# A change to a kernel

A Trainium2 kernel in raw Bass. Each change is traced through the code before it is run; then its result is given, and at the end why.

## The inputs

The reference program's inputs, by name, type and shape:

~~~text
L0_attn_x: float32 [16, 256, 128]
L0_attn_gamma_in: float32 [128]
L0_attn_Wq: float32 [128, 1024]
L0_attn_Wk: float32 [128, 1024]
L0_attn_Wv: float32 [128, 1024]
L0_attn_gnn_w: float32 [2, 64, 64]
L0_attn_gnn_b: float32 [2, 64]
L0_attn_lin_w: float32 [64, 64]
L0_attn_lin_b: float32 [64]
L0_attn_Wo: float32 [1024, 128]
L0_attn_gamma_out: float32 [128]
L0_ffn_norm_weight: float32 [128]
L0_ffn_router_weight: float32 [8, 128]
L0_ffn_gate_up_weight: float32 [8, 704, 128]
L0_ffn_down_weight: float32 [8, 128, 352]
L0_ffn_residual_alpha: float32 []
~~~

## The kernel

This version passes the check below. Parts that the changes do not touch are left out, as marked.

~~~python
from contextlib import ExitStack
import concourse.bass as bass
from concourse import mybir
P = 128
BATCHES, TOKENS, DIM = 16, 256, 128
HEADS, DHEAD = 16, 64
PAIRS = HEADS // 2
TILES = TOKENS // P
HD = HEADS * DHEAD
ALL = BATCHES * TOKENS
EXPERTS, HID = 8, 352
SORTED = BATCHES - 2
# ... lines 13 to 16 left out
SIDE = TILES * CHOICES
ROOM = SORTED * TILES
STEPS = SORTED * SIDE + EXPERTS
# ... lines 20 to 22 left out
CLEAR = 8
CHUNKS = [(c, min(P, HID - c)) for c in range(0, HID, P)]
NC = len(CHUNKS)
# ... lines 26 to 35 left out
        self.sem, self.per = sem, per
    def wait(self, engine, turn, k):
        engine.wait_ge(self.sem, turn * self.per + k)
def build_program(nc, x, wq, wk, wv, wvT, gnn_w, gnn_b, lin_wT, lin_b, wo, gamma_in, gamma_out,
                  norm_w, routerT, guT, downT, alpha, slots, out):
    ctx = ExitStack()
    attn = ExitStack()
    def sb(name, shape, dt=f32, where=ctx):
        return where.enter_context(nc.sbuf_tensor(name, shape, dt))
    def sem(name):
        return ctx.enter_context(nc.semaphore(name))
    with ctx:
        bank = [ctx.enter_context(nc.psum_tensor(f"bank{i}", [P, 512], f32)) for i in range(8)]
        x_all = sb("x_all", [P, BATCHES * TILES, DIM])
        y_all = sb("y_all", [P, BATCHES * TILES, DIM])
        ident = sb("ident", [P, P])
        half = sb("half", [P, TILES])
# ... lines 53 to 58 stand in the diff
        gin = sb("gin", [P, 1])
        yb = sb("yb", [P, 1])
        yT = sb("yT", [P, TOKENS])
# ... lines 62 to 66 left out
        t4 = sb("t4", [P, TILES, DIM])
        z4 = sb("z4", [P, TILES, DIM])
        sq4 = sb("sq4", [P, TILES, DIM])
# ... lines 70 to 74 left out
        iot = sb("iot", [P, EXPERTS])
# ... lines 76 to 80 left out
        eq_bf = sb("eq_bf", [P, SIDE + 1, EXPERTS], bf16)
        zero = sb("zero", [P, CLEAR * DIM])
        comb = sb("comb", [P, BT, EXPERTS])
        before_bf = sb("before_bf", [P, P], bf16)
        ones_bf = sb("ones_bf", [P, P], bf16)
        first_row = sb("first_row", [P, EXPERTS])
        next_row = sb("next_row", [P, EXPERTS])
# ... lines 88 to 91 left out
        tile_from = sb("tile_from", [P, ROOM])
        step_no = sb("step_no", [P, STEPS])
        upto = sb("upto", [P, EXPERTS, EXPERTS])
# ... lines 95 to 108 left out
        def at(name, shape, dt=f32):
            return sb(name, shape, dt, attn)
        raw = at("raw", [P, 3, HD])
        wvt = at("wvt", [P, PAIRS, P])
        linT = at("linT", [P, P])
        maskf = at("maskf", [P, P])
        before_f = at("before_f", [P, P])
        w_hi = at("w_hi", [P, 2, HD], f32r)
        w_lo = at("w_lo", [P, 2, HD], f32r)
        v_hi = at("v_hi", [P, HD], f32r)
        v_lo = at("v_lo", [P, HD], f32r)
# ... lines 120 to 124 left out
        kT = at("kT", [P, 2, 2, TOKENS])
# ... lines 126 to 136 left out
        wo_sb = at("wo_sb", [P, PAIRS, P])
        gw = at("gw", [P, 2, P])
        gb = at("gb", [P, 2])
        cy_hi = at("cy_hi", [P, P], f32r)
        cy_lo = at("cy_lo", [P, P], f32r)
        lwo = at("lwo", [P, PAIRS, P])
        ident_bf = at("ident_bf", [P, P], bf16)
        mask = at("mask", [P, 2, P], bf16)
        idw = at("idw", [P, 2 * P])
# ... lines 146 to 160 left out
        dn = sb("dn", [P, EXPERTS, NC, DIM])
# ... lines 162 to 164 left out
        shT = sb("shT", [P, 2, NC, P])
        zt = sb("zt", [P, 2, BLOCK], f32r)
        zout = sb("zout", [P, UNROLL, DIM])
        got = sb("got", [P, UNROLL, CHOICES, DIM])
# ... lines 169 to 178 stand in the diff
        a_xt = Signal(sem("a_xt"), 1)
        d_xt = Signal(sem("d_xt"), 1)
# ... lines 181 to 188 left out
        p_deg = Signal(sem("p_deg"), PAIRS)
# ... lines 190 to 222 left out
        d_fin, w_out = sem("d_fin"), sem("w_out")
        def xt(t):
# ... lines 225 to 231 stand in the diff
        TABLES = 11
        LOGITS, PLACES = slice(0, TILES * EXPERTS), slice(0, (SIDE + 1) * EXPERTS)
# ... lines 234 to 237 left out
        def live(g, i):
            return not isinstance(g, int) or 0 <= step(g, i) < STEPS
# ... lines 240 to 243 left out
        block = ctx.enter_context(nc.Block())
        @block.sync
# ... lines 246 to 273 stand in the diff
                if e >= 2:
                    sp.wait_ge(k_gu, 2 * (e - 1))
                sp.dma_start(raw_gu[:, e % 2, :], guT[e]).then_inc(w_gu[e % 2], 16)
            def rows_of(regs, g):
                if isinstance(g, int) and not 0 <= g < GROUPS:
                    return None
                sp.load(regs, step_row[0:1, bass.ds(g * UNROLL, UNROLL)])
                return [sp.snap(r, min_val=0, max_val=SLOT_ROWS - P) for r in regs]
            def load(g, i, row):
                if live(g, i - UNROLL):
                    s_tz.wait(sp, step(g, i - UNROLL), 1)
                sp.dma_start(zin[:, i, :], slots[bass.ds(row, P), :]).then_inc(w_zin[i].sem, 16)
            def store(g, i, row):
                d_zout.wait(sp, step(g, i), 1)
                sp.dma_start(slots[bass.ds(row, P), :], zout[:, i, :]).then_inc(w_zout[i].sem, 16)
# ... lines 289 to 296 left out
            store_reg = [sp.alloc_register(f"store_row{i}") for i in range(UNROLL)]
            sp.wait_ge(d_tab, TABLES)
            for g in range(2):
                sorted_group(g)
            with sp.Fori(2, GROUPS) as g:
# ... lines 302 to 305 left out
            for t in range(0, ROOM, BT):
                sp.wait_ge(d_fin, 2 * (t + BT))
                sp.dma_start(ov[:, t:t + BT, :], x_all[:, t:t + BT, :]).then_inc(w_out, 16)
            sp.wait_ge(d_acc, EXPERTS)
            sp.dma_start(ov[:, ROOM:, :], acc[:, :, :]).then_inc(w_out, 16)
# ... lines 311 to 342 stand in the diff
            def graph(b, n):
                s = n % 3
                d_w.wait(pool, b, n + 1)
                nc.gpsimd.tensor_tensor(ea[:, s], ea[:, s],
                                        wgt[:, s, 0:2].unsqueeze(2).to_broadcast([P, 2, P]), ALU.mult)
                nc.gpsimd.tensor_tensor(eb[:, s], eb[:, s],
                                        wgt[:, s, 2:4].unsqueeze(2).to_broadcast([P, 2, 2 * P]),
                                        ALU.mult).then_inc(p_g.sem, 1)
                nc.gpsimd.tensor_tensor(deg[:, s], den[:, s, :].unsqueeze(2).to_broadcast([P, 4, DHEAD]),
                                        rs[:, s, :].unsqueeze(2).to_broadcast([P, 4, DHEAD]),
                                        ALU.mult).then_inc(p_deg.sem, 1)
            def token_power(p, i):
                d_st.wait(pool, p, POWERS[i])
                nc.gpsimd.tensor_tensor(rs4[:, :], ve4[:, :], half[:, :], ALU.pow).then_inc(p_st.sem, 1)
# ... lines 357 to 359 left out
            def phase2(b, before, after):
# ... lines 361 to 364 left out
                if before is not None:
                    token_power(before, 1)
                if after is not None:
                    deviation(after, 1, 7)
                if before is not None:
                    token_power(before, 2)
            def phase1(b, before):
                for n in range(PAIRS):
                    if before is not None and n == PAIRS - 3:
                        d_pl.wait(pool, before, 6)
                    graph(b, n)
                    if before is not None and n == PAIRS - 3:
                        scatter(before, 0)
                    if before is not None and n >= PAIRS - 3:
# ... lines 379 to 390 stand in the diff
            with pool.Fori(1, BATCHES - 1) as b:
                phase2(b, b - 1, b + 1)
# ... lines 393 to 398 left out
            for q in range(ROOM):
# ... lines 400 to 407 left out
        def _(pe):
            def product(o, st, mo, first, last, **more):
                nc_mm = nc.tensor.matmul
                return nc_mm(o, st, mo, start=first, stop=last, **more)
            def product3(o, st_hi, st_lo, mo_hi, mo_lo, first=True, last=True, **more):
# ... lines 413 to 430 stand in the diff
                    mm = nc.tensor.transpose(bank[6][:, xt(t)], xn[:, t, :], ident[:, :])
# ... lines 432 to 437 stand in the diff
                product3(bank[1 + c][:, :], xt_hi[:, xt(t)], xt_lo[:, xt(t)],
                         v_hi[:, cols], v_lo[:, cols]).then_inc(s_v.sem, 1)
            def queries_keys(b, n):
# ... lines 441 to 445 left out
                cols = slice(n * P, (n + 1) * P)
                product3(bank[0][:, 0:TOKENS], w_hi[:, 0, cols], w_lo[:, 0, cols], xt_hi[:, :], xt_lo[:, :])
                product3(bank[0][:, TOKENS:], w_hi[:, 1, cols], w_lo[:, 1, cols],
                         xt_hi[:, :], xt_lo[:, :]).then_inc(s_qk.sem, 1)
            def scores(b, n):
# ... lines 451 to 457 left out
                product(bank[1][:, 0:2 * P], q[:, xt(0)], k[:, :, xt(0)], False, True).then_inc(s_s.sem, 1)
# ... lines 459 to 464 left out
            def transposes(b, n):
# ... lines 466 to 474 left out
                for a in range(2):
                    mm = nc.tensor.transpose(bank[4][:, a * P:(a + 1) * P], eb[:, s, a, P:], ident[:, :])
                mm.then_inc(s_t.sem, 1)
            def mixed(o, left, n):
                for tile, moving, cols in ((0, gt0, slice(0, TOKENS)), (1, gt1, slice(P, TOKENS))):
                    for a in range(2):
                        rows = slice(a * DHEAD, (a + 1) * DHEAD)
                        mm = product(o[rows, cols], left(tile, a), moving[:, n, a, :], tile == 0,
                                     tile == 1, skip_group_check=True)
                return mm
            def differences(b, n):
# ... lines 486 to 491 left out
                for t in range(TILES):
                    mm = nc.tensor.transpose(bank[5][:, TOKENS + t * P:TOKENS + (t + 1) * P],
                                             vnat[:, t, n * P:(n + 1) * P], ident[:, :])
                mm.then_inc(s_d.sem, 1)
            def degrees(b, n):
                p_deg.wait(pe, b, n + 1)
                if n >= 1:
                    d_a.wait(pe, b, n)
                for t in range(TILES):
                    mm = nc.tensor.transpose(
                        bank[6][:, xt(t)],
                        deg[:, n % 3, 2 * t:2 * t + 2, :].rearrange("p a c -> p (a c)"), ident[:, :])
                mm.then_inc(s_deg.sem, 1)
            def output_natural(b):
                d_yT.wait(pe, b, 1)
                for t in range(TILES):
# ... lines 508 to 513 stand in the diff
                product(bank[n % 2][:, 0:TOKENS], gw[:, 0, :], gvT[:, n, :], True, True).then_inc(s_f1.sem, 1)
            def layer2_in(b, n):
                a_f1.wait(pe, b, n + 1)
                if n >= 2:
                    a_g1.wait(pe, b, n - 1)
                for t in range(TILES):
                    mm = product(bank[2 + n % 2][:, xt(t)], f1T[:, n % 4, xt(t)], gw[:, 1, :], True, True)
                mm.then_inc(s_g1.sem, 1)
            def layer2(b, n):
                a_g1.wait(pe, b, n + 1)
                if n >= 2:
                    d_z2.wait(pe, b, n - 1)
                mixed(bank[4 + n % 2][:, 0:TOKENS],
                      lambda t, a: g1[:, n % 2, t, a * DHEAD:(a + 1) * DHEAD], n).then_inc(s_h2.sem, 1)
# ... lines 528 to 533 stand in the diff
                product(bank[7][:, 0:TOKENS], lwo[:, n, :], f2T[:, n % 2, :], False, False)
            def output_attended(b, pairs):
                if pairs[0] == 0:
                    d_a.wait(pe, b, PAIRS)
                for n in pairs:
                    mm = product(bank[7][:, 0:TOKENS], wo_sb[:, n, :], aT[:, n, :], False, n == PAIRS - 1)
                if n == PAIRS - 1:
                    mm.then_inc(s_y.sem, 1)
            HALVES = (range(0, PAIRS // 2), range(PAIRS // 2, PAIRS))
            def phase1(b, before, tokens_of=None):
                for n in range(PAIRS + 2):
                    if n == PAIRS + 1:
                        layer1(b, 1)
                        if tokens_of is not None:
                            d_pl.wait(pe, tokens_of, 3)
                        output_start(b, before)
                    if n >= 2:
                        transposes(b, n - 2)
                    if n + 1 < PAIRS:
# ... lines 553 to 558 stand in the diff
                        if n == 2:
                            d_ch.wait(pe, tokens_of, 1)
                        if n == 4:
                            d_y.wait(pe, before, 1)
                            places(tokens_of)
                    if n == 0 and before is not None:
                        output_graph(before, PAIRS - 1)
                    if n <= 1 and before is not None:
# ... lines 567 to 601 left out
            def tokens_transposed(p, o):
                d_st.wait(pe, p, NORMED)
                for t in range(TILES):
                    mm = nc.tensor.transpose(o[:, xt(t)], z4[:, t, :], ident[:, :])
                mm.then_inc(s_zt.sem, 1)
            def logits(p, o):
                a_zt.wait(pe, p, 1)
                for t in range(TILES):
                    mm = product(o[:, t * EXPERTS:(t + 1) * EXPERTS], zT[:, xt(t)], rtT[:, :], True, True)
                mm.then_inc(s_lg.sem, 1)
            def places(p):
# ... lines 613 to 615 left out
                for c in range(SIDE):
                    mm = product(o[:, c + 1:, :], ones_bf[:, :],
                                 eq_bf[:, c:c + 1, :].to_broadcast([P, SIDE - c, EXPERTS]), False, c == SIDE - 1,
                                 skip_group_check=True)
                mm.then_inc(s_pre.sem, 1)
# ... lines 621 to 627 left out
            def slots_transposed(g, i):
# ... lines 629 to 632 left out
                nc.tensor.transpose(bank[4][:, 0:P], zin[:, s, :], ident[:, :]).then_inc(s_tz.sem, 1)
            def sorted_gate_up(g, i, expert):
# ... lines 635 to 643 left out
                for part in range(2):
                    mm = product3(bank[2 * part + i % 2][:, 0:HID], sz_hi[:, i % 2, :], sz_lo[:, i % 2, :],
                                  half_of(gu_hi, part), half_of(gu_lo, part))
                    if part == 0:
                        mm.then_inc(s_gu.sem, 1)
                mm.then_inc(s_gu.sem, 1)
            def hidden_transposed(g, i):
# ... lines 651 to 655 left out
                for c in range(NC):
                    mm = nc.tensor.transpose(bank[5 + i % 2][:, xt(c)], shid[:, i % 2, xt(c)], ident[:, :])
                mm.then_inc(s_ht.sem, 1)
            def sorted_down(g, i, expert):
# ... lines 660 to 665 left out
                for c in range(NC):
                    mm = product(bank[7][:, 0:DIM], shT[:, i % 2, c, :],
                                 dn[:, bass.ds(e, 1), c, :].rearrange("p o d -> p (o d)"), c == 0, c == NC - 1)
                mm.then_inc(s_down.sem, 1)
# ... lines 670 to 683 left out
            def kept_tokens(g, i):
                if isinstance(g, int):
# ... lines 686 to 695 left out
            def sorted_stage():
                d_z1.wait(pe, BATCHES - 1, PAIRS)
                a_g1.wait(pe, BATCHES - 1, PAIRS)
# ... lines 699 to 704 stand in the diff
                    sorted_group(g)
                expert = {i - UNROLL: e for i, e in sorted_group(GROUPS - 1).items()}
# ... lines 707 to 709 left out
            def gate_up(i):
                e, c = i // NC, i % NC
                at_, n = CHUNKS[c]
                for part, o, done in ((0, bank[i % 2], s_gt), (1, bank[2 + i % 2], s_up)):
                    cols = slice(part * HID + at_, part * HID + at_ + n)
                    if part == 0 and i >= 2:
                        pe.wait_ge(a_sg, i - 1)
                    if part == 1 and i >= 2:
# ... lines 718 to 720 left out
            def down(e):
                pe.wait_ge(d_h, (e + 1) * NC)
                if e >= 2:
                    pe.wait_ge(d_acc, e - 1)
                for t in range(BT):
                    for c, (_, n) in enumerate(CHUNKS):
                        mm = product(bank[4 + e % 2][:, xt(t)], hT[0:n, e % 2, c, xt(t)], dn[0:n, e, c, :],
                                     c == 0, c == NC - 1)
                mm.then_inc(s_dn, 1)
            def every_expert():
                pe.wait_ge(d_zt, 2 * KEPT)
                d_hid.wait(pe, STEPS, 0)
                for i in range(EXPERTS * NC):
                    gate_up(i)
                    if i == 0:
                        a_ht.wait(pe, STEPS, 0)
                        pe.wait_ge(d_comb, KEPT)
# ... lines 738 to 749 stand in the diff
            with pe.Fori(1, BATCHES - 1) as b:
                phase2(b, b - 1, b + 1)
# ... lines 752 to 759 left out
            sorted_stage()
            every_expert()
        @block.scalar
# ... lines 763 to 774 stand in the diff
                    s_f1.wait(act, earlier, PAIRS)
                copy(xt_hi[:, :], bank[6][:, 0:TOKENS], scale=gin[:, :]).then_inc(a_xt.sem, 1)
            def values(b, c):
                s_v.wait(act, b, c + 1)
                t, h = c // 2, c % 2
# ... lines 780 to 785 stand in the diff
                    done = copy(kT[rows, n % 2, a, :], bank[0][rows, TOKENS:], scale=SCALE)
                done.then_inc(a_qk.sem, 1)
# ... lines 788 to 796 left out
            def graph(b, n):
                s_t.wait(act, b, n + 1)
                copy(gt0[:, n, :, :], bank[3][:, :].rearrange("p (a i) -> p a i", a=2))
                copy(gt1[:, n, :, :], bank[4][:, 0:2 * P].rearrange("p (a i) -> p a i", a=2)).then_inc(a_gt.sem, 1)
            def differences(b, n):
                s_d.wait(act, b, n + 1)
                copy(gvT[:, n, :], bank[5][:, 0:TOKENS])
                copy(vT[:, n, :], bank[5][:, TOKENS:]).then_inc(a_d.sem, 1)
# ... lines 805 to 808 left out
            def layer2_in(b, n):
                s_g1.wait(act, b, n + 1)
                copy(g1[:, n % 2, :, :],
# ... lines 812 to 816 left out
            def phase1(b, tokens_of=None):
                for n in range(PAIRS + 2):
                    if n >= 2:
                        graph(b, n - 2)
                    if n + 1 < PAIRS:
                        queries_keys(b, n + 1)
# ... lines 823 to 828 stand in the diff
                        differences(b, n - 2)
                    if tokens_of is not None and n == 2:
                        shares_ratio(tokens_of)
            def phase2(b, before, after):
                layer2_in(b, 0)
                for n in range(2, PAIRS + 2):
# ... lines 835 to 838 left out
                    if n == 8 and after is not None:
                        x_high(after, b)
                    if after is not None and n == 9:
# ... lines 842 to 848 left out
            def tokens_transposed(p, o):
                s_zt.wait(act, p, 1)
                copy(zT[:, :], o[:, 0:TOKENS], scale=normw[:, :]).then_inc(a_zt.sem, 1)
# ... lines 852 to 854 left out
            def slots_high(g, i):
# ... lines 856 to 860 left out
                copy(sz_hi[:, i % 2, :], bank[4][:, 0:P], scale=normw[:, :]).then_inc(a_zh.sem, 1)
# ... lines 862 to 868 left out
            def hidden_transposed(g, i):
# ... lines 870 to 874 left out
                copy(shT[:, i % 2, :, :],
                     bank[5 + i % 2][:, 0:NC * P].rearrange("p (c n) -> p c n", c=NC)).then_inc(a_ht.sem, 1)
# ... lines 877 to 894 left out
            def every_expert():
                for i in range(EXPERTS * NC):
                    n = CHUNKS[i % NC][1]
                    act.wait_ge(s_gt, i + 1)
# ... lines 899 to 907 stand in the diff
                values(0, c)
            phase1(0)
# ... lines 910 to 916 left out
            shares_ratio(BATCHES - 1)
            every_expert()
# ... lines 919 to 949 stand in the diff
            def stats(b, src, step):
                for t in range(TILES):
                    done = V.bn_stats(stat[:, t, :], src(t))
# ... lines 953 to 960 left out
            def normalise(b, step, power, o, src):
# ... lines 962 to 968 left out
            def norm_step(b, i):
                if i == 0:
                    stats(b, x_tile(b), 0)
                if i == 1:
                    aggregate(b, 1)
                if i == 2:
                    normalise(b, 3, 1, xh, x_tile(b))
                if i == 3:
                    wait_ahead(d_ln, b, 4)
                    stats(b, lambda t: xh[:, t, :], 4)
                if i == 4:
                    aggregate(b, 5)
                if i == 5:
                    normalise(b, 7, 2, xn, lambda t: xh[:, t, :])
            def x_low(b):
                a_xt.wait(dve, b, 1)
                V.scalar_tensor_tensor(xt_lo[:, :], bank[6][:, 0:TOKENS], gin[:, :],
                                       xt_hi[:, :].bitcast(f32), ALU.mult, ALU.subtract).then_inc(d_xt.sem, 1)
# ... lines 987 to 1006 left out
            def difference(b, n):
                a_d.wait(dve, b, n + 1)
                V.tensor_tensor(dT[:, :], gvT[:, n, :], vT[:, n, :], ALU.subtract).then_inc(d_d.sem, 1)
# ... lines 1010 to 1013 left out
            def output_bias(b):
                s_y.wait(dve, b, 1)
                V.tensor_scalar(yT[:, :], bank[7][:, 0:TOKENS], yb[:, :], None, ALU.add).then_inc(d_yT.sem, 1)
# ... lines 1017 to 1020 left out
            def phase1(b, before, tokens_of=None):
                for n in range(PAIRS + 2):
# ... lines 1023 to 1026 left out
                    if n < PAIRS:
                        maxima(b, n, 0)
                    if n >= 3:
# ... lines 1030 to 1035 stand in the diff
                        output_kept(before)
                    if tokens_of is not None:
                        routing(tokens_of, n)
                    if n >= PAIRS:
                        layer1_out(b, n - PAIRS)
                        if before is not None:
# ... lines 1042 to 1067 left out
            def split_gate_up(e):
# ... lines 1069 to 1071 left out
                V.tensor_tensor(gu_lo[:, e, :], raw_gu[:, e % 2, :], gu_hi[:, e, :].bitcast(f32),
                                ALU.subtract).then_inc(k_gu, 1)
# ... lines 1074 to 1083 left out
            def norm_tokens(p, step):
# ... lines 1085 to 1134 left out
                elif step == 9:
                    s = Steps(d_st, p, 11)
                    for t in range(TILES):
                        last = V.scalar_tensor_tensor(sq4[:, t, :], t4[:, t, :], 1.0, t4[:, t, :], ALU.mult,
# ... lines 1139 to 1151 left out
            def choose(p, part, o=None):
# ... lines 1153 to 1162 left out
                elif part == 1:
# ... lines 1164 to 1170 left out
                    for r in range(CHOICES):
                        last = V.tensor_tensor(eq[:, r, :, :], iot[:, :].unsqueeze(1).to_broadcast([P, TILES, EXPERTS]),
# ... lines 1173 to 1213 left out
            def step_table(i):
# ... lines 1215 to 1246 left out
                if i == 5:
                    dve.wait_ge(d_tab, 10)
                    V.tensor_tensor(step_f[:, 1, :], step_f[:, 1, :], step_no[:, :], ALU.add).then_inc(k_row, 1)
                    dve.wait_ge(k_row, 1)
                    then(V.tensor_scalar(step_row[:, :], step_f[:, 1, :], float(P), None, ALU.mult))
            def slots_low(g, i):
# ... lines 1253 to 1255 left out
                V.scalar_tensor_tensor(sz_lo[:, i % 2, :], bank[4][:, 0:P], normw[:, :],
                                       sz_hi[:, i % 2, :].bitcast(f32), ALU.mult, ALU.subtract).then_inc(d_zlo.sem, 1)
# ... lines 1258 to 1266 left out
            def slots_out(g, i):
# ... lines 1268 to 1273 left out
                V.tensor_copy(zout[:, s, :], bank[7][:, 0:DIM]).then_inc(d_zout.sem, 1)
            def kept_split(p):
                m = p - SORTED
                cols = slice(m * TOKENS, (m + 1) * TOKENS)
                a_zt.wait(dve, p, 1)
                V.tensor_copy(zt[:, 0, cols], zT[:, :]).then_inc(d_zt, 1)
                dve.wait_ge(d_zt, 2 * m + 1)
                V.tensor_tensor(zt[:, 1, cols], zT[:, :], zt[:, 0, cols].bitcast(f32), ALU.subtract).then_inc(d_zt, 1)
            def kept_weights(p):
                m = p - SORTED
                d_ch.wait(dve, p, d_ch.per)
                for r in range(CHOICES):
                    last = V.tensor_tensor(eq[:, r, :, :], eq[:, r, :, :],
# ... lines 1287 to 1343 left out
            def add_expert(e):
# ... lines 1345 to 1347 left out
                for t in range(BT):
                    src = x_all[:, ROOM + t, :] if e == 0 else acc[:, t, :]
                    last = V.scalar_tensor_tensor(acc[:, t, :], bank[4 + e % 2][:, xt(t)], comb[:, t, e:e + 1], src,
# ... lines 1351 to 1360 left out
            def every_expert():
                q = 0
                for i in range(EXPERTS * NC):
                    hidden(i)
                    if i % NC == 1 and i > NC:
                        add_expert(i // NC - 1)
                    if i >= 3:
                        finish(q)
                        q += 1
                add_expert(EXPERTS - 1)
# ... lines 1371 to 1381 stand in the diff
            with dve.Fori(1, BATCHES - 2) as b:
                phase2(b, b - 1, b + 1)
# ... lines 1384 to 1389 left out
def kernel(**inputs):
# ... lines 1391 to 1394 left out
    given = dict(
        x=a["attn_x"].reshape(ALL, DIM), wq=a["attn_Wq"], wk=a["attn_Wk"], wv=a["attn_Wv"],
        wvT=a["attn_Wv"].T, gnn_w=a["attn_gnn_w"], gnn_b=a["attn_gnn_b"], lin_wT=a["attn_lin_w"].T,
        lin_b=a["attn_lin_b"].reshape(DHEAD, 1), wo=a["attn_Wo"], gamma_in=a["attn_gamma_in"].reshape(DIM, 1),
        gamma_out=a["attn_gamma_out"].reshape(1, DIM), norm_w=a["ffn_norm_weight"].reshape(DIM, 1),
        routerT=a["ffn_router_weight"].T, guT=a["ffn_gate_up_weight"].transpose(0, 2, 1),
# ... lines 1401 to 1409 left out
~~~

## The check

Each version is built for the chip and then run in the instruction-level simulator with its race detector on. The run must end, and the outputs must be finite and agree with the reference within bounds. A version can fail by a data race, a semaphore race, a deadlock, NaN or inf, wrong values, a read of memory that it has not written, or a refusal by the build. The simulator fills memory that was never written with NaN and refuses most reads of bytes that still belong to an earlier tile.

## Change 1, to the kernel above

~~~diff
--- before.py
+++ after.py
@@ -53,6 +53,7 @@
         gout = sb("gout", [P, DIM])
         normw = sb("normw", [P, 1])
         hold = sb("hold", [P, 1])
+        warm = sb("warm", [P, 1])
         rtT = sb("rtT", [P, EXPERTS])
         alph = sb("alph", [P, 1])
         lb = sb("lb", [P, 1])
@@ -169,10 +170,14 @@
         hT = sb("hT", [P, 2, NC, BLOCK])
         sg = sb("sg", [P, 2, BLOCK])
         acc = sb("acc", [P, BT, DIM])
-        w_x0, w_x, w_w, w_small = sem("w_x0"), sem("w_x"), sem("w_w"), sem("w_small")
+        w_x0, w_x, w_small, w_fold = sem("w_x0"), sem("w_x"), sem("w_small"), sem("w_fold")
+        w_gin, w_raw = sem("w_gin"), [sem(f"w_raw{i}") for i in range(3)]
         w_gu = [sem(f"w_gu{i}") for i in range(2)]
         w_dn = sem("w_dn")
-        k_pool, k_dve, k_pe, k_act = sem("k_pool"), sem("k_dve"), sem("k_pe"), sem("k_act")
+        k_pads, k_half, k_ident, k_kt, k_idw = sem("k_pads"), sem("k_half"), sem("k_ident"), sem("k_kt"), sem("k_idw")
+        k_consts, k_shape, k_dn0 = sem("k_consts"), sem("k_shape"), sem("k_dn0")
+        k_high, k_low, k_vlow, k_casts = sem("k_high"), sem("k_low"), sem("k_vlow"), sem("k_casts")
+        k_fold, k_kept, k_cy, k_alph = sem("k_fold"), sem("k_kept"), sem("k_cy"), sem("k_alph")
         d_ln = Signal(sem("d_ln"), 8)
         p_ln = Signal(sem("p_ln"), 2)
         s_xt = Signal(sem("s_xt"), 1)
@@ -225,7 +230,8 @@
             return slice(t * P, (t + 1) * P)
         def tokens(b):
             return bass.ds(b * TILES, TILES)
-        SMALL_ALL = 17 * 16
+        SMALL_ALL = 12 * 16
+        FOLD_ALL = 6 * 16
         POWERS = (3, 9, 13)
         NORMED = 14
         GAP, ONE_HOT = 3, 7
@@ -246,28 +252,35 @@
         def _(sp):
             xv = x.rearrange("(t p) d -> p t d", p=P)
             sp.dma_start(x_all[:, 0:TILES, :], xv[:, 0:TILES, :]).then_inc(w_x0, 16)
-            for dst, src in ((gin[:, :], gamma_in), (normw[:, :], norm_w), (rtT[:, :], routerT),
-                             (gout[:, :], gamma_out.to_broadcast([P, DIM])),
-                             (alph[:, :], alpha.to_broadcast([P, 1]))):
-                sp.dma_start(dst, src).then_inc(w_small, 16)
-            for n, w in enumerate((wq, wk, wv)):
-                sp.dma_start(raw[:, n, :], w).then_inc(w_w, 16)
-            sp.dma_start(wvt[:, :, :], wvT.rearrange("(g p) d -> p g d", p=P)).then_inc(w_w, 16)
-            sp.dma_start(wo_sb[:, :, :], wo.rearrange("(g p) d -> p g d", p=P)).then_inc(w_w, 16)
-            sp.wait_ge(k_pool, 1)
+            sp.dma_start(raw[:, 0, :], wq).then_inc(w_raw[0], 16)
+            sp.dma_start(raw[:, 1, :], wk).then_inc(w_raw[1], 16)
+            sp.dma_start(gin[:, :], gamma_in).then_inc(w_gin, 16)
+            sp.dma_start(raw[:, 2, :], wv).then_inc(w_raw[2], 16)
+            sp.dma_start(wo_sb[:, :, :], wo.rearrange("(g p) d -> p g d", p=P)).then_inc(w_fold, 16)
+            sp.dma_start(wvt[:, :, :], wvT.rearrange("(g p) d -> p g d", p=P)).then_inc(w_fold, 16)
+            sp.wait_ge(k_pads, 1)
+            for h in range(2):
+                at_ = slice(h * DHEAD, (h + 1) * DHEAD)
+                sp.dma_start(linT[at_, at_], lin_wT).then_inc(w_fold, 16)
+                sp.dma_start(lb[at_, :], lin_b).then_inc(w_fold, 16)
             for h in range(2):
                 at_ = slice(h * DHEAD, (h + 1) * DHEAD)
                 for l in range(2):
                     sp.dma_start(gw[at_, l, at_], gnn_w[l]).then_inc(w_small, 16)
                     sp.dma_start(gb[at_, l:l + 1], gnn_b[l:l + 1, :].rearrange("o d -> d o")).then_inc(w_small, 16)
-                sp.dma_start(linT[at_, at_], lin_wT).then_inc(w_small, 16)
-                sp.dma_start(lb[at_, :], lin_b).then_inc(w_small, 16)
+            for dst, src in ((normw[:, :], norm_w), (rtT[:, :], routerT),
+                             (gout[:, :], gamma_out.to_broadcast([P, DIM])),
+                             (alph[:, :], alpha.to_broadcast([P, 1]))):
+                sp.dma_start(dst, src).then_inc(w_small, 16)
             sp.dma_start(x_all[:, TILES:, :], xv[:, TILES:, :]).then_inc(w_x, 16)
-            sp.wait_ge(k_pool, 3)
+            sp.wait_ge(k_consts, 1)
             for r in range(0, SLOT_ROWS, CLEAR * P):
                 sp.dma_start(slots[r:r + CLEAR * P, :].rearrange("(p r) d -> p (r d)", p=P),
                              zero[:, :]).then_inc(w_clear, 16)
-            sp.wait_ge(k_dve, 5)
+            sp.wait_ge(k_low, 2)
+            sp.wait_ge(k_vlow, 2)
+            sp.wait_ge(k_casts, 2)
+            sp.wait_ge(k_fold, 3)
             for c, (at_, n) in enumerate(CHUNKS):
                 sp.dma_start(dn[0:n, :, c, :], downT[:, at_:at_ + n, :].rearrange("e p d -> p e d")).then_inc(w_dn, 16)
             for e in range(EXPERTS):
@@ -311,32 +324,42 @@
             sp.wait_ge(w_out, 16 * (ROOM // BT + 1))
         @block.gpsimd
         def _(pool):
+            nc.gpsimd.memset(half[:, :], -0.5).then_inc(k_half, 1)
             nc.gpsimd.memset(gw[:, :, :], 0.0)
-            nc.gpsimd.memset(linT[:, :], 0.0).then_inc(k_pool, 1)
-            nc.gpsimd.memset(half[:, :], -0.5)
-            nc.gpsimd.memset(zero[:, :], 0.0)
-            nc.gpsimd.memset(before_f[:, :], 1.0)
-            nc.gpsimd.memset(upto[:, :, :], 1.0)
-            nc.gpsimd.memset(ones_bf[:, :], 1.0)
-            nc.gpsimd.memset(eq_bf[:, :, :], 0.0)
+            nc.gpsimd.memset(linT[:, :], 0.0).then_inc(k_pads, 1)
             nc.gpsimd.memset(ident[:, :], 0.0)
-            nc.gpsimd.memset(idw[:, :], 0.0)
             nc.gpsimd.memset(maskf[:, :], 0.0)
-            nc.gpsimd.memset(kT[:, :, :, :], 0.0).then_inc(k_pool, 1)
-            pool.wait_ge(k_pool, 2)
-            for m in (ident[:, :], idw[:, P:2 * P]):
-                nc.gpsimd.affine_select(out=m, in_=m, compare_op=ALU.not_equal, fill=1.0,
-                                        base=0, pattern=[[-1, P]], channel_multiplier=1)
+            nc.gpsimd.memset(idw[:, :], 0.0).then_inc(k_shape, 1)
+            pool.wait_ge(k_shape, 1)
+            nc.gpsimd.affine_select(out=ident[:, :], in_=ident[:, :], compare_op=ALU.not_equal, fill=1.0,
+                                    base=0, pattern=[[-1, P]], channel_multiplier=1)
             nc.gpsimd.affine_select(out=maskf[:, :], in_=maskf[:, :], compare_op=ALU.is_ge, fill=MASKED,
-                                    base=0, pattern=[[-1, P]], channel_multiplier=1)
-            nc.gpsimd.affine_select(out=before_f[:, :], in_=before_f[:, :], compare_op=ALU.is_gt, fill=0.0,
-                                    base=0, pattern=[[1, P]], channel_multiplier=-1)
-            nc.gpsimd.affine_select(out=upto[:, :, :], in_=upto[:, :, :], compare_op=ALU.is_ge, fill=0.0,
-                                    base=0, pattern=[[1, EXPERTS], [-1, EXPERTS]], channel_multiplier=0)
-            for o, by in ((iot, 1), (first_row, ROOM * P), (next_row, ROOM * P), (tile_from, P), (step_no, 1)):
-                done = nc.gpsimd.iota(o[:, :], pattern=[[by, o.shape[1]]], base=0, channel_multiplier=0,
-                                      allow_small_or_imprecise_dtypes=True)
-            done.then_inc(k_pool, 1)
+                                    base=0, pattern=[[-1, P]], channel_multiplier=1).then_inc(k_ident, 1)
+            def more_constants():
+                nc.gpsimd.affine_select(out=idw[:, P:2 * P], in_=idw[:, P:2 * P], compare_op=ALU.not_equal, fill=1.0,
+                                        base=0, pattern=[[-1, P]], channel_multiplier=1).then_inc(k_idw, 1)
+                nc.gpsimd.memset(kT[:, :, :, :], 0.0).then_inc(k_kt, 1)
+            def low_values():
+                pool.wait_ge(k_high, 3)
+                for h in range(2):
+                    cols = slice(h * 512, (h + 1) * 512)
+                    nc.gpsimd.tensor_tensor(v_lo[:, cols], raw[:, 2, cols], v_hi[:, cols].bitcast(f32),
+                                            ALU.subtract).then_inc(k_vlow, 1)
+            def late_constants():
+                nc.gpsimd.memset(zero[:, :], 0.0)
+                nc.gpsimd.memset(before_f[:, :], 1.0)
+                nc.gpsimd.memset(upto[:, :, :], 1.0)
+                nc.gpsimd.memset(ones_bf[:, :], 1.0)
+                nc.gpsimd.memset(eq_bf[:, :, :], 0.0).then_inc(k_shape, 1)
+                pool.wait_ge(k_shape, 2)
+                nc.gpsimd.affine_select(out=before_f[:, :], in_=before_f[:, :], compare_op=ALU.is_gt, fill=0.0,
+                                        base=0, pattern=[[1, P]], channel_multiplier=-1)
+                nc.gpsimd.affine_select(out=upto[:, :, :], in_=upto[:, :, :], compare_op=ALU.is_ge, fill=0.0,
+                                        base=0, pattern=[[1, EXPERTS], [-1, EXPERTS]], channel_multiplier=0)
+                for o, by in ((iot, 1), (first_row, ROOM * P), (next_row, ROOM * P), (tile_from, P), (step_no, 1)):
+                    done = nc.gpsimd.iota(o[:, :], pattern=[[by, o.shape[1]]], base=0, channel_multiplier=0,
+                                          allow_small_or_imprecise_dtypes=True)
+                done.then_inc(k_consts, 1)
             def deviation(b, step, d_step):
                 d_ln.wait(pool, b, d_step)
                 nc.gpsimd.tensor_tensor(rstd[:, :], ve[:, :], half[:, 0:TILES], ALU.pow).then_inc(p_ln.sem, 1)
@@ -379,12 +402,19 @@
                         scatter(before, n - (PAIRS - 4))
                 if before is not None:
                     z_free.wait(pool, before, z_free.per)
+            pool.wait_ge(k_half, 1)
             deviation(0, 0, 3)
+            more_constants()
             deviation(0, 1, 7)
-            pool.wait_ge(k_dve, 5)
-            nc.gpsimd.memset(dn[CHUNKS[-1][1]:P, :, NC - 1, :], 0.0).then_inc(k_pool, 1)
-            pool.wait_ge(k_pool, 4)
+            low_values()
+            late_constants()
             phase1(0, None)
+            p_deg.wait(pool, 0, PAIRS)
+            pool.wait_ge(k_low, 2)
+            pool.wait_ge(k_vlow, 2)
+            pool.wait_ge(k_casts, 2)
+            pool.wait_ge(k_fold, 3)
+            nc.gpsimd.memset(dn[CHUNKS[-1][1]:P, :, NC - 1, :], 0.0).then_inc(k_dn0, 1)
             phase2(0, None, 1)
             phase1(1, None)
             pool.wait_ge(w_clear, 16 * (SLOT_ROWS // (CLEAR * P)))
@@ -413,18 +443,21 @@
                 product(o, st_hi, mo_lo, first, False, **more)
                 product(o, st_lo, mo_hi, False, False, **more)
                 return product(o, st_hi, mo_hi, False, last, **more)
-            def prepare_weights():
-                pe.wait_ge(k_pool, 3)
-                pe.wait_ge(w_w, 5 * 16)
-                pe.wait_ge(w_small, SMALL_ALL)
+            def folded_lin(part):
+                if part == 0:
+                    pe.wait_ge(w_fold, FOLD_ALL)
+                else:
+                    pe.wait_ge(k_kept, 1)
+                for g in range(4 * part, 4 * part + 4):
+                    mm = product(bank[7][:, (g % 4) * P:(g % 4 + 1) * P], linT[:, :], wo_sb[:, g, :], True, True)
+                mm.then_inc(k_fold, 1)
+            def folded_rest():
+                pe.wait_ge(k_kept, 2)
                 for g in range(PAIRS):
-                    mm = product(bank[2 + g // 4][:, (g % 4) * P:(g % 4 + 1) * P], linT[:, :], wo_sb[:, g, :], True, True)
-                mm.then_inc(k_pe, 1)
+                    product(bank[7][:, 0:P], wvt[:, g, :], wo_sb[:, g, :], g == 0, g == PAIRS - 1)
                 for g in range(PAIRS):
-                    mm = product(bank[4][:, 0:P], wvt[:, g, :], wo_sb[:, g, :], g == 0, g == PAIRS - 1)
-                for g in range(PAIRS):
-                    mm = product(bank[5][:, 0:1], wo_sb[:, g, :], lb[:, :], g == 0, g == PAIRS - 1)
-                mm.then_inc(k_pe, 1)
+                    mm = product(bank[7][:, P:P + 1], wo_sb[:, g, :], lb[:, :], g == 0, g == PAIRS - 1)
+                mm.then_inc(k_fold, 1)
             def x_transposed(b):
                 d_ln.wait(pe, b, 8)
                 for t in range(TILES):
@@ -432,6 +465,8 @@
                 mm.then_inc(s_xt.sem, 1)
             def values(b, c, earlier):
                 t, h = c // 2, c % 2
+                if earlier is None and c == 0:
+                    pe.wait_ge(k_vlow, 2)
                 if earlier is not None:
                     (d_z1, a_g1, a_g1, d_z2)[c].wait(pe, earlier, (PAIRS, PAIRS - 1, PAIRS, PAIRS - 1)[c])
                 cols = slice(h * 512, (h + 1) * 512)
@@ -508,6 +543,8 @@
                     mm = nc.tensor.transpose(bank[7][:, xt(t)], yT[:, xt(t)], ident[:, :])
                 mm.then_inc(s_yn.sem, 1)
             def layer1(b, n):
+                if isinstance(b, int) and b == 0 and n == 0:
+                    pe.wait_ge(w_small, SMALL_ALL)
                 a_d.wait(pe, b, n + 1)
                 if n >= 2:
                     d_z1.wait(pe, b, n - 1)
@@ -528,6 +565,8 @@
             def output_start(b, before):
                 if before is not None:
                     d_y.wait(pe, before, 1)
+                else:
+                    pe.wait_ge(k_cy, 2)
                 product3(bank[7][:, 0:TOKENS], cy_hi[:, :], cy_lo[:, :], xt_hi[:, :], xt_lo[:, :], last=False)
             def output_graph(b, n):
                 a_f2.wait(pe, b, n + 1)
@@ -553,6 +592,11 @@
                         queries_keys(b, n + 1)
                     if n < PAIRS:
                         scores(b, n)
+                    if before is None:
+                        if n in (2, 3):
+                            folded_lin(n - 2)
+                        if n == 4:
+                            folded_rest()
                     if tokens_of is not None:
                         if n == 1:
                             logits(tokens_of, bank[6])
@@ -699,6 +743,7 @@
                 d_z2.wait(pe, BATCHES - 1, PAIRS)
                 pe.wait_ge(k_gu, 2 * EXPERTS)
                 pe.wait_ge(w_dn, 16 * NC)
+                pe.wait_ge(k_dn0, 1)
                 for g in range(2):
                     sorted_group(g)
                 with pe.Fori(2, GROUPS - 1) as g:
@@ -738,12 +783,13 @@
                     if i % NC == 0 and i > 0:
                         down(i // NC - 1)
                 down(EXPERTS - 1)
-            prepare_weights()
+            pe.wait_ge(k_ident, 1)
             x_transposed(0)
-            pe.wait_ge(k_dve, 5)
+            pe.wait_ge(k_low, 2)
             queries_keys(0, 0)
             for c in range(4):
                 values(0, c, None)
+            pe.wait_ge(k_casts, 1)
             phase1(0, None)
             phase2(0, None, 1)
             phase1(1, 0)
@@ -763,12 +809,14 @@
         def _(act):
             def copy(o, i, **more):
                 return nc.scalar.activation(o, i, ACT.Copy, **more)
-            def prepare_weights():
-                act.wait_ge(k_pe, 1)
-                copy(lwo[:, 0:4, :], bank[2][:, :].rearrange("p (g n) -> p g n", g=4))
-                copy(lwo[:, 4:8, :], bank[3][:, :].rearrange("p (g n) -> p g n", g=4))
-                act.wait_ge(k_pe, 2)
-                copy(yb[:, :], bank[5][:, 0:1]).then_inc(k_act, 1)
+            def high_weights():
+                for n, o in ((0, w_hi[:, 0, :]), (1, w_hi[:, 1, :]), (2, v_hi[:, :])):
+                    act.wait_ge(w_raw[n], 16)
+                    copy(o, raw[:, n, :]).then_inc(k_high, 1)
+            def folded_lin(part):
+                act.wait_ge(k_fold, part + 1)
+                copy(lwo[:, 4 * part:4 * part + 4, :],
+                     bank[7][:, :].rearrange("p (g n) -> p g n", g=4)).then_inc(k_kept, 1)
             def x_high(b, earlier):
                 s_xt.wait(act, b, 1)
                 if earlier is not None:
@@ -780,6 +828,8 @@
                 copy(vnat[:, t, h * 512:(h + 1) * 512], bank[1 + c][:, :]).then_inc(a_v.sem, 1)
             def queries_keys(b, n):
                 s_qk.wait(act, b, n + 1)
+                if isinstance(b, int) and b == 0 and n == 0:
+                    act.wait_ge(k_kt, 1)
                 copy(qT[:, n % 2, :], bank[0][:, 0:TOKENS])
                 for a in range(2):
                     rows = slice(a * DHEAD, (a + 1) * DHEAD)
@@ -823,6 +873,11 @@
                     if n < PAIRS:
                         exps(b, n, 0)
                         exps(b, n, 1)
+                    if isinstance(b, int) and b == 0:
+                        if n in (2, 3):
+                            folded_lin(n - 2)
+                    if isinstance(b, int) and b == 0 and n == PAIRS:
+                        act.wait_ge(w_small, SMALL_ALL)
                     if n >= PAIRS:
                         gelu1(b, n - PAIRS)
                     if n >= 2:
@@ -899,9 +954,10 @@
                     if i >= 2:
                         act.wait_ge(d_h, i - 1)
                     nc.scalar.activation(sg[0:n, i % 2, :], bank[i % 2][0:n, :], ACT.Silu).then_inc(a_sg, 1)
-            act.wait_ge(w_small, SMALL_ALL)
-            act.wait_ge(k_pool, 2)
-            prepare_weights()
+            act.wait_ge(k_half, 1)
+            copy(warm[:, :], half[:, 0:1])
+            high_weights()
+            act.wait_ge(w_gin, 16)
             x_high(0, None)
             queries_keys(0, 0)
             for c in range(4):
@@ -919,31 +975,30 @@
         @block.vector
         def _(dve):
             V = nc.vector
-            def prepare_weights():
-                dve.wait_ge(k_pool, 3)
+            def low_weights(n):
+                dve.wait_ge(k_high, n + 1)
+                V.tensor_tensor(w_lo[:, n, :], raw[:, n, :], w_hi[:, n, :].bitcast(f32),
+                                ALU.subtract).then_inc(k_low, 1)
+            def mask_casts():
+                dve.wait_ge(k_ident, 1)
                 V.tensor_copy(ident_bf[:, :], ident[:, :])
-                V.tensor_copy(before_bf[:, :], before_f[:, :])
                 for a in range(2):
-                    V.tensor_copy(mask[:, a, :], maskf[:, :])
-                dve.wait_ge(w_w, 5 * 16)
-                V.tensor_copy(v_hi[:, :], raw[:, 2, :])
-                for n in range(2):
-                    done = V.tensor_copy(w_hi[:, n, :], raw[:, n, :])
-                done.then_inc(k_dve, 1)
-                dve.wait_ge(k_dve, 1)
-                V.tensor_tensor(v_lo[:, :], raw[:, 2, :], v_hi[:, :].bitcast(f32), ALU.subtract)
-                for n in range(2):
-                    done = V.tensor_tensor(w_lo[:, n, :], raw[:, n, :], w_hi[:, n, :].bitcast(f32), ALU.subtract)
-                done.then_inc(k_dve, 1)
-                dve.wait_ge(k_pe, 2)
-                V.tensor_copy(cy_hi[:, :], bank[4][:, 0:P]).then_inc(k_dve, 1)
-                dve.wait_ge(k_dve, 3)
-                V.tensor_tensor(cy_lo[:, :], bank[4][:, 0:P], cy_hi[:, :].bitcast(f32),
-                                ALU.subtract).then_inc(k_dve, 1)
-                dve.wait_ge(k_act, 1)
+                    done = V.tensor_copy(mask[:, a, :], maskf[:, :])
+                done.then_inc(k_casts, 1)
+            def before_cast():
+                dve.wait_ge(k_consts, 1)
+                V.tensor_copy(before_bf[:, :], before_f[:, :]).then_inc(k_casts, 1)
+            def folded_values():
+                dve.wait_ge(k_fold, 3)
+                V.tensor_copy(yb[:, :], bank[7][:, P:P + 1])
+                V.tensor_copy(cy_hi[:, :], bank[7][:, 0:P]).then_inc(k_cy, 1)
+                dve.wait_ge(k_cy, 1)
+                V.tensor_tensor(cy_lo[:, :], bank[7][:, 0:P], cy_hi[:, :].bitcast(f32),
+                                ALU.subtract).then_inc(k_cy, 1)
+            def small_weights():
                 dve.wait_ge(w_small, SMALL_ALL)
-                dve.wait_ge(k_dve, 4)
-                V.tensor_scalar(alph[:, :], alph[:, :], -0.5, 2.0, ALU.max, ALU.min).then_inc(k_dve, 1)
+                V.tensor_scalar(alph[:, :], alph[:, :], -0.5, 2.0, ALU.max, ALU.min).then_inc(k_alph, 1)
+                dve.wait_ge(k_alph, 1)
             def wait_ahead(signal, turn, k):
                 signal.wait(dve, turn, k)
                 V.memset(hold[:, :], 0.0)
@@ -1030,6 +1085,8 @@
                         attended(b, n - 3)
                     if n < PAIRS:
                         maxima(b, n, 1)
+                    if before is None and n == 4:
+                        folded_values()
                     if n == 2 and before is not None:
                         output_bias(before)
                     if n == 3 and before is not None:
@@ -1371,11 +1428,18 @@
                 for q in range(q, ROOM):
                     finish(q)
             dve.wait_ge(w_x0, 16)
-            for i in range(6):
+            for i in range(5):
                 norm_step(0, i)
-            prepare_weights()
+            low_weights(0)
+            norm_step(0, 5)
+            low_weights(1)
+            dve.wait_ge(w_gin, 16)
             x_low(0)
+            mask_casts()
+            before_cast()
+            dve.wait_ge(k_idw, 1)
             phase1(0, None)
+            small_weights()
             dve.wait_ge(w_x, 16)
             phase2(0, None, 1)
             phase1(1, 0)
~~~

### Trace

1. Hunks in order.
- New tile `warm` [P,1].
- `w_w`, `k_pool`, `k_dve`, `k_pe`, `k_act` give way to one semaphore per event.
- `SMALL_ALL` becomes 12·16, and `FOLD_ALL` is 6·16.
- sp: loads reordered; clears wait `k_consts`; `dn` and `raw_gu` loads wait `k_low` 2, `k_vlow` 2, `k_casts` 2, `k_fold` 3.
- pool: constants split into early, `more_constants`, `late_constants`; `v_lo` moves to GpSimd.
- pool main: the `dn` memset moves behind `phase1(0)`.
- pe: `folded_lin` and `folded_rest` now use bank[7].
- pe: new waits in `values`, `layer1`, `output_start`, `sorted_stage`; folds run at n=2,3,4 when `before is None`.
- act: `high_weights`, `folded_lin`, waits on `k_kt`, `w_small`, `w_gin`.
- dve: `low_weights`, `mask_casts`, `before_cast`, `folded_values` at n=4, `small_weights`.

2. DMA counts. `w_fold`: `wo_sb`, `wvt`, and 2×(`linT`, `lb`) make 6, or 96 = `FOLD_ALL`. `w_small`: 2×2×2 = 8 plus 4 make 12, or 192. `w_raw[n]` and `w_gin` carry one DMA each. Every wait names the full total, so no partial count can meet it.

3. Compute counts. `k_high` 3 (act), `k_low` 2 (dve), `k_vlow` 2 (pool), `k_casts` 2 (dve), `k_fold` 3 (pe), `k_kept` 2 (act), `k_cy` 2 (dve), `k_shape` 2 (pool). Each has a single producer. `k_shape` has a pool wait at 1 before its second increment is issued. `k_kept` 1 is waited on before `k_fold` 2 exists, and `k_kept` 2 needs `k_fold` 2. `k_cy` 2 follows `dve.wait_ge(k_cy, 1)`.

4. Fold calls. Do they run once? pe and dve call `phase1(0, None)` then `phase1(1, 0)`, so `before is None` holds for batch 0 only among the printed calls. act tests `b == 0`. The pool's `phase1(1, None)` contains no fold.

5. Bank[7] by hand.
- n=2: pe waits `w_fold` 96, writes columns 0:512 (g=0..3, each start and stop), `k_fold`=1. act copies to `lwo[:,0:4]`, `k_kept`=1.
- n=3: pe waits `k_kept` 1, writes g=4..7, `k_fold`=2. act copies to `lwo[:,4:8]`, `k_kept`=2.
- n=4: pe waits `k_kept` 2, accumulates columns 0:128 over g=0..7, then column 128.

Does the second group's start spoil the first? The Trainium skill, PSUM — Partial Sum Buffer, says a first matmul clears the written-bits of the bank but keeps the data. The first group is finished by then, so columns 0:128 survive. Column 128 is overwritten at g=0 and added for g=1..7.

dve waits `k_fold` 3 and reads bank[7] into `yb`, `cy_hi`, `cy_lo`. act's reads ended before pe's wait on `k_kept` 2, so act and dve never share the bank. `output_start(0, None)` writes bank[7] at n=9 behind `pe.wait_ge(k_cy, 2)`.

6. Is there a cycle in these waits? act's `folded_lin(0)` at n=2 follows `exps(0,2,·)`, which needs pe's `scores(0,2)`, issued just before the pe fold. pe at n=3 waits `k_kept` 1; act reaches it after `graph(0,0)`, `queries_keys(0,3)` and `exps(0,2)`, all fed by pe work of n≤2. The same holds one trip later. dve at n=4 waits `k_fold` 3, which needs act through `exps(0,3,1)`; that rests on `maxima(0,3,·)`, already issued. The waits inside `scores` and `exps` are left out.

7. Start-up chain. pool: `deviation(0,0,3)` needs `d_ln` 3, `deviation(0,1,7)` needs `d_ln` 7 from `norm_step(0,4)`. dve `low_weights(0)` needs `k_high` 1, which needs only `k_half` and `w_raw[0]`. `low_values` needs `k_high` 3. `late_constants` gives `k_consts`, which `before_cast` awaits after `x_low(0)`; pool depends on nothing dve issues later. sp's `k_consts` wait comes after all weight loads but those of `dn` and `raw_gu`, and after the `x_all` load. The chain ends.

8. First reads of moved constants.
- `half`: pool and act both wait `k_half`.
- `ident`, `maskf`: `k_ident` sits on the second `affine_select`; pe and `mask_casts` wait on it. `ident` comes from the preceding pool instruction, each core writing its own partitions before it starts the next.
- `idw`: memset before `k_shape` 1, select gives `k_idw`; dve waits before `phase1`. Its readers are left out. pe's `k_casts` 1 does not name `k_idw`, but `x_transposed(0)` follows `d_ln` 8, which follows `deviation(0,1,7)`, issued after `more_constants`.
- `kT`: act waits `k_kt` before its first write; pe reads after `a_qk`.
- `mask`, `ident_bf`: pe waits `k_casts` 1 before `scores`.
- `gin`: act and dve both wait `w_gin`.
- `zero`, `iot`, `eq_bf`, `ones_bf`, `upto`: behind `k_shape` 2 and `k_consts`; sp and dve wait on it.
- `gw`, `linT`: memsets precede their DMAs through `k_pads`.

9. Split weights. pe's `k_low` 2 covers `w_lo[:,1]`, made after `k_high` 2, so both `w_hi` halves are in. `k_vlow` 2 follows `k_high` 3, covering `v_hi`. `raw[:, n]` reaches dve and pool through act's `w_raw[n]` wait and `k_high`. Operands: act writes f32r SBUF tiles by Copy as `xt_hi` is written. The GpSimd `tensor_tensor` has only SBUF operands, 512 columns at offsets 0 and 512 of 1024. Whether GpSimd may write an f32r output, the Trainium skill does not say; this stays open.

10. `w_small` users. pe waits in `layer1(0,0)`, act at n=8 before `gelu1(0,0)`, dve only after `phase1(0)`. Does `layer1_out(0,·)` on dve read `gb` earlier? Its body is left out; `d_z1` protects the bank pe's `layer1` writes, and that matmul is behind `w_small`. `alph` is clamped and self-waited through `k_alph`.

11. Space reuse. `dn` and later tiles are allocated after the `at` tiles, and the guards before their loads point to shared bytes with start-up tiles; the close of `attn` is left out. What did the old `k_dve` 5 cover, and is each item still covered?
- `raw`: act reads precede `k_high`, so `k_low` 2 and `k_vlow` 2 cover all readers.
- `maskf`, `before_f`: `k_casts` 2.
- `wvt`, `linT`: last read by matmuls up to `k_fold` 3. The Trainium skill, TensorE: Matmul & The Clock Gate, states matmuls end in program order.

sp and the pool memset carry all four waits. The memset covers partitions 96:128 of chunk 2 (352−256 = 96) and the DMA covers 0:96, which are disjoint. pe adds `k_dn0` before `sorted_stage` reads `dn`. `p_deg.wait(pool, 0, 8)` is met by pool's own eight increments.

12. Later readers. `lwo` is read in `output_graph` after pe's `k_kept` 2 wait. `yb` is read on dve in `phase1(1, 0)`, after `k_cy` waits on the same queue. `warm` adds one small tile.

13. Weighing. No printed line yields a race, a miscount or a cycle. The riskiest new access is the threefold reuse of bank[7], closed by `pe.wait_ge(k_kept, ·)`, `dve.wait_ge(k_fold, 3)` and `pe.wait_ge(k_cy, 2)`. Open risks are the f32r output on GpSimd and an increment covering an earlier instruction of its queue. The forecast is a pass.

Verdict before the run: it passes the check (chance of passing: 66 in 100).

### Result

The version failed with a data race.

~~~text
RaceCondition: Serialization hazard (Pool instruction with Q7 core 0 writing SBUF partitions 96-111 then Pool instruction with Q7 core 6 writing SBUF partitions 96-111): the earlier instruction is Pool instruction #56 and engine Pool is only synchronized with Pool instructions through #55 when the current instruction issues; two Q7 cores both reading, or both writing, the same 16 SBUF partitions at the same time can corrupt data and hang the Pool engine (seen on trn2 hardware). Make the Pool engine wait for the earlier instruction's completion before it issues the current one.
Earlier instruction:
I-452 :  PL Memset wait:S[k_fold]>=3 out=[dt.float32@dn_set+295168:[[3072, 32], [384, 8], [1, 128]]] mode=Const constant=0  update:S[k_dn0]++1
Current instruction:
I-454 :  PL TensorTensor wait:S[d_ln]>=11 out=[dt.float32@rstd_set:[[2, 128], [1, 2]]] in=[dt.float32@ve_set:[[2, 128], [1, 2]], dt.float32@half_set:[[2, 128], [1, 2]]] op=AluOpType.pow  update:S[p_ln]++1
~~~

## Trying a fix

The message sets I-452, the Pool memset of `dn[CHUNKS[-1][1]:P, ...]`, against I-454, the tensor_tensor of `deviation` on `rstd`. HID is 352, so the last chunk holds 96 rows and the memset starts at partition 96: core 0 takes partitions 96-111. I-454 starts at partition 0, so core 6 takes the same ones. Its only wait is `d_ln` at 11, and Pool is synchronized through #55 while the memset is #56. The change renamed the increment to `k_dn0` but dropped the old `pool.wait_ge(k_pool, 4)` that followed the memset; only pe waits on `k_dn0`. Pool has to wait for that completion before `phase2(0, None, 1)`. The other printed Pool writes of the start-up begin at partition 0, and `p_deg` guards the near side, so one wait suffices.

~~~diff
--- before.py
+++ after.py
@@ -416,4 +416,5 @@
             pool.wait_ge(k_fold, 3)
             nc.gpsimd.memset(dn[CHUNKS[-1][1]:P, :, NC - 1, :], 0.0).then_inc(k_dn0, 1)
+            pool.wait_ge(k_dn0, 1)
             phase2(0, None, 1)
             phase1(1, None)
~~~

The wait on `k_dn0` at 1 names the memset's own increment, so Pool issues `deviation` only after all its cores have finished partitions 96 to 127. The semaphore has one increment and no reset in the printed lines, so the count holds for pe as well, and the memset waits on nothing that Pool issues later. No new cycle or space arises. What remains is a second fault behind the first, in the moved loads or in reused space. Chance of passing: 84 in 100.

The patched version passed the check.

The run confirms that the wait on `k_dn0` clears the reported fault and that no second one shows in the simulator; the patched version was not run on a chip. The patch cures the fault by a real completion wait. It gives up only the overlap of the memset's tail with the `deviation` that follows, and keeps the change's hunks. The run does not show that pe's own wait on `k_dn0` in `sorted_stage` is needed beside it: the kernel before the change had no such wait there and passed with Pool's wait after the memset.

## Why change 1 failed

The deciding rule comes from the message: two Q7 cores must not both write, or both read, the same 16 SBUF partitions at once, even where the two writes go to different tensors. The Trainium skill, GPSIMD Engine Reference, agrees that consecutive Pool instructions are no barrier between cores. In the earlier kernel the wait directly after the memset protected these lines. The message reports corruption and hangs seen on trn2; no chip run is shown here.

The trace in hindsight. Step 11 visited the memset but looked only backwards and at other engines: "sp and the pool memset carry all four waits" and "pe adds `k_dn0` before `sorted_stage` reads `dn`". It asked what the deleted wait for `k_dve` 5 had covered, but no step asked that of the deleted `pool.wait_ge(k_pool, 4)`, and no step looked at the next Pool instruction.

The diff prints that deleted wait right under the old memset, a wait of Pool on its own instruction. Step 11 had also computed the start partition 96, which sets this memset apart from the Pool instructions around it.

Step 13's "No printed line yields a race" is therefore false. Step 8's argument that each core finishes its own partitions first holds for `ident`; it does not keep a memset that starts at 96 apart from a following Pool instruction that starts at partition 0, where another core writes the same partitions. The patched version keeps the f32r GpSimd output left open in step 9, so that output does not fail the check. The counts in steps 2, 3 and 5 recount correctly.

To carry over. Where the operands of two Pool compute instructions start at different partitions, different cores may take the same 16 partitions. Check that Pool waits for the earlier instruction's completion before it issues a later one in which another core writes partitions that the earlier one writes, or reads partitions that it reads, even in another tensor, or reads bytes that it wrote. When semaphores are split or renamed, match every deleted same-engine wait to a new one, or to a reason why the order is no longer needed or is kept another way.
